# A change to a kernel

A Trainium2 kernel in Tile for eight cores. Each change is traced through the code before it is run; then its result is given, and at the end why.

## The inputs

From the reference program:

~~~python
kernel_name = 'mk_pixart_resid_d1_seqx_r8_8ba66b'
~~~

The reference program's inputs, by name, type and shape, before any split over the cores:

~~~text
x: bfloat16 [128, 64, 128]
cond_1024: bfloat16 [128, 128]
ctx_1024: bfloat16 [128, 64, 128]
L0_xcond_attn1_wq: bfloat16 [128, 1024]
L0_xcond_attn1_wk: bfloat16 [128, 1024]
L0_xcond_attn1_wv: bfloat16 [128, 1024]
L0_xcond_attn1_wo: bfloat16 [1024, 128]
L0_xcond_attn1_bo: bfloat16 [128]
L0_xcond_attn2_wq: bfloat16 [128, 1024]
L0_xcond_attn2_wk: bfloat16 [128, 1024]
L0_xcond_attn2_wv: bfloat16 [128, 1024]
L0_xcond_attn2_wo: bfloat16 [1024, 128]
L0_xcond_attn2_bo: bfloat16 [128]
L0_xcond_ff_w1: bfloat16 [128, 1024]
L0_xcond_ff_b1: bfloat16 [1024]
L0_xcond_ff_w2: bfloat16 [512, 128]
L0_xcond_ff_b2: bfloat16 [128]
L0_xcond_norm1_w: bfloat16 [128, 256]
L0_xcond_norm1_b: bfloat16 [256]
L0_xcond_norm2_w: bfloat16 [128, 256]
L0_xcond_norm2_b: bfloat16 [256]
L0_xcond_norm3_w: bfloat16 [128, 256]
L0_xcond_norm3_b: bfloat16 [256]
L0_ffn_wqkv: bfloat16 [24, 128]
L0_ffn_w1: bfloat16 [8, 704, 128]
L0_ffn_w2: bfloat16 [8, 128, 352]
~~~

## The kernel

This version passes the check below.

~~~python
import numpy as np
import concourse.bass as bass
import concourse.tile as tile
from concourse import mybir
from concourse.kernels.custom_comms import mesh
dt = mybir.dt
A = mybir.AluOpType
AF = mybir.ActivationFunctionType
AX = mybir.AxisListType
F32, F32R, F16, BF16, U32 = dt.float32, dt.float32r, dt.float16, dt.bfloat16, dt.uint32
NG, NE, NF = 4, 8, 352
EPS = 1e-5
WARM = 7
MSTART, PADG = 8, 0
ZMIN, ZMAX = 1e-20, 1e30
FO = (0, 128, 224)
def input_shard_spec():
    s = (("core_a", "core_b", "hbm"), None, None)
    return {"x": s, "ctx_1024": s, "cond_1024": s[:2]}
def kernel(tc, ins, outs):
    nc = tc.nc
    out = outs[0]
    W = {k[len("L0_xcond_"):]: v for k, v in ins.items() if k.startswith("L0_xcond_")}
    x, cond, ctx = ins["x"], ins["cond_1024"], ins["ctx_1024"]
    xf = x[:, :, :].rearrange("b s d -> (b s) d")
    cf = ctx[:, :, :].rearrange("b s d -> (b s) d")
    import contextlib
    st = contextlib.ExitStack()
    with st:
        cp = st.enter_context(tc.tile_pool(name="const", bufs=1))
        gp = st.enter_context(tc.tile_pool(name="grp", bufs=2))
        sp = st.enter_context(tc.tile_pool(name="small", bufs=3))
        pp = st.enter_context(tc.tile_pool(name="ps", bufs=8, space=bass.MemoryType.PSUM))
        BANKS = {'ye': 1, 'ps': 7}
        KIND = {"s": "moe", "ag": "moe", "z": "ye", "ye": "ye", "bad": "ye", "nT": "side", "m": "side", "sb": "side"}
        def psum(name="ps"):
            k = KIND.get(name, "ps")
            k = k if k in BANKS else "ps"
            return pp.tile([128, 512], F32, name=name, tag=k, bufs=BANKS[k])
        def const(shape, dtype, name):
            return cp.tile(shape, dtype, name=name)
        x0 = const([128, 8, 128], BF16, "x0")
        xr = xf.rearrange("(g p i) d -> p g i d", p=128, i=2)
        x0g = x0[:].rearrange("p (g i) d -> p g i d", i=2)
        nc.sync.dma_start(out=x0g[:, 0], in_=xr[:, 0])
        condT = const([128, 16], BF16, "condT")
        nc.scalar.dma_start_transpose(out=condT[:], in_=cond[:, :])
        def wload(name, eng, shape=None, ap=None):
            t = const(shape or [128, 1024], BF16, name)
            eng.dma_start(out=t[:], in_=ap if ap is not None else W[name][:, :])
            return t
        nw, nb, wts, rows = {}, {}, {}, {}
        def load_norm(i, eng):
            nw[i] = wload(f"norm{i}_w", eng, [128, 256])
            nb[i] = wload(f"norm{i}_b", eng, [128, 2], W[f"norm{i}_b"][:].rearrange("(h p) -> p h", p=128))
        def load_row(nm, eng):
            rows[nm] = const([128, 128], BF16, "r" + nm)
            eng.dma_start(out=rows[nm][:], in_=W[nm][:].partition_broadcast(128))
        nw[1] = wload("norm1_w", nc.sync, [128, 256])
        nb[1] = wload("norm1_b", nc.scalar, [128, 2], W["norm1_b"][:].rearrange("(h p) -> p h", p=128))
        wvr = gp.tile([128, 2, 1024], BF16, name="wvr", tag="P")
        def load_attn(i, what):
            for c in what:
                if c == "v":
                    nc.sync.dma_start(out=wvr[:, i - 1], in_=W[f"attn{i}_wv"][:, :])
                elif c == "o":
                    wts["o", i] = wload(f"attn{i}_wo", nc.sync, [128, 8, 128], W[f"attn{i}_wo"][:, :].rearrange("(hp p) d -> p hp d", p=128))
                else:
                    wts[c, i] = wload(f"attn{i}_w{c}", nc.sync)
        load_attn(1, "k")
        load_attn(1, "q")
        load_attn(1, "v")
        nc.scalar.dma_start(out=x0g[:, 1:], in_=xr[:, 1:])
        ctxT = const([128, 1024], BF16, "ctxT")
        KB = [const([128, 2, 8, 2, 64, 4], BF16, "KB0")]
        VB = [const([128, 2, 2, 4, 2, 64, 4], BF16, "VB0")]
        K2B = [KB[0][:, i].bitcast(F16) for i in range(2)]
        V2B = [VB[0][:, i].bitcast(F16) for i in range(2)]
        flat = lambda t: t[:].rearrange("p a b c k d -> p (a b c k d)").bitcast(F32)
        flat7 = lambda t: t[:].rearrange("p a b c d k e -> p (a b c d k e)").bitcast(F32)
        mhalf = const([128, 4], F32, "mhalf")
        nc.gpsimd.memset(mhalf[:], -0.5)
        io = sp.tile([128, 128], dt.int32, name="io", tag="ic", bufs=2)
        nc.gpsimd.iota(io[:], pattern=[[1, 128]], base=0, channel_multiplier=-1)
        ip = const([128, 1], dt.int32, "ip")
        nc.gpsimd.iota(ip[:], pattern=[[0, 1]], base=0, channel_multiplier=1)
        ic = sp.tile([128, 128], dt.int32, name="ic", tag="ic", bufs=2)
        nc.gpsimd.iota(ic[:], pattern=[[1, 128]], base=0, channel_multiplier=0)
        nc.vector.memset(flat(KB[0])[:, :2048], 0.0)
        ident = const([128, 128], F32, "ident")
        nc.vector.tensor_scalar(ident[:], io[:], 0, None, A.is_equal)
        nc.gpsimd.memset(flat(KB[0])[:, 2048:], 0.0)
        for i in range(WARM):
            wps = psum("warm")
            nc.tensor.matmul(wps[:], lhsT=KB[0][:, 0, 0].rearrange("p a k b -> p (a k b)")[:, :128],
                             rhs=KB[0][:, 0, 0].rearrange("p a k b -> p (a k b)"), start=True, stop=True)
        emb = {}
        def make_emb(i):
            if i > 1:
                yield
            ps = psum()
            for h in range(2):
                nc.tensor.matmul(ps[:, h * 16:h * 16 + 16], lhsT=nw[i][:, h * 128:h * 128 + 128], rhs=condT[:], start=True, stop=True)
            e = const([128, 2, 16], F32, f"emb{i}")
            b1 = const([128, 2], F32, f"embb{i}")
            nc.gpsimd.tensor_copy(b1[:], nb[i][:])
            nc.gpsimd.tensor_scalar(b1[:, 0:1], b1[:, 0:1], 1.0, None, A.add)
            for h in range(2):
                nc.vector.tensor_scalar(e[:, h, :], ps[:, h * 16:h * 16 + 16], b1[:, h:h + 1], None, A.add)
            emb[i] = e
            yield
        xl = const([128, 8, 128], F32, "xl")
        def ln_stats(src, n=2):
            mv = sp.tile([128, n, 2], F32, name="mv", tag=f"mv{n}", bufs=6 if n == 2 else 2)
            for i in range(n):
                s6 = sp.tile([128, 6], F32, name="s6", tag="s6")
                nc.vector.bn_stats(s6[:], src(i))
                nc.vector.bn_aggr(mv[:, i, :], s6[:])
            return mv
        def power(mv, mul, add, name):
            n = mv.shape[1]
            ve = sp.tile([128, n], F32, name="ve", tag=f"ve{n}", bufs=3 if n == 2 else 1)
            nc.gpsimd.tensor_scalar(ve[:], mv[:, :, 1], mul, add, A.mult, A.add)
            rs = sp.tile([128, n], F32, name=name, tag=f"{name}{n}", bufs=3 if n == 2 else 1)
            nc.gpsimd.tensor_tensor(rs[:], ve[:], mhalf[:, :n], A.pow)
            return rs
        def normed(i, src, mv, rs, name):
            n = sp.tile([128, 128], F32, name=name, tag="nrm", bufs=4)
            nc.vector.tensor_scalar(n[:], src, mv[:, i, 0:1], rs[:, i:i + 1], A.subtract, A.mult)
            return n
        def transpose2(tiles):
            ps = psum("nT")
            for i, n in enumerate(tiles):
                nc.tensor.transpose(ps[:, i * 128:(i + 1) * 128], n[:], ident[:])
            return ps
        def adaln(g, which, ps):
            e = emb[which]
            sc = e[:, 0, g * 4:g * 4 + 4]
            sh = e[:, 1, g * 4:g * 4 + 4]
            v = lambda ap: ap.rearrange("p (b q) -> p b q", b=4)
            t1 = sp.tile([128, 256], F32, name="t1", tag="t1", bufs=2)
            nc.vector.tensor_tensor(t1[:].rearrange("p (b q i) -> p b q i", b=4, i=2), ps[:, :256].rearrange("p (i b q) -> p b q i", i=2, b=4),
                                    sc[:, :, None, None].to_broadcast([128, 4, 32, 2]), A.mult)
            t2 = sp.tile([128, 256], F32, name="t2", tag="t2", bufs=2)
            nc.gpsimd.tensor_tensor(v(t2[:]), v(t1[:]), sh[:, :, None].to_broadcast([128, 4, 64]), A.add)
            hT = gp.tile([128, 2, 256], BF16, name="hT", tag="hT", bufs=4)
            st8["hT", which, g] = hT
            yield
            nc.scalar.copy(hT[:, 0, :], t2[:])
            nc.gpsimd.tensor_tensor(hT[:, 1, :], t2[:], hT[:, 0, :], A.subtract)
        def split(dst_hi, dst_lo, ps):
            nc.scalar.copy(dst_hi, ps)
            nc.vector.tensor_tensor(dst_lo, ps, dst_hi, A.subtract)
        def two(ap):
            return ap.rearrange("p (c q) -> p c q", c=2)
        wvp = {}
        def permute_wv(i, eng):
            wvp[i] = const([128, 2, 2, 64, 4], BF16, f"wvp{i}")
            wr = wvr[:, i - 1].rearrange("d (b a h x) -> d h b x a", b=2, a=4, h=2)
            for h2 in range(2):
                for hb in range(2):
                    eng.tensor_copy(wvp[i][:, h2, hb], wr[:, h2, hb])
        def wv_half(i, h2):
            return wvp[i][:, h2].rearrange("d b x a -> d (b x a)")
        def kperm(ap):
            return ap.rearrange("p c k b -> p c b k")
        def tile_of(ap, i):
            return ap.rearrange("p (q i) -> p i q", i=2)[:, i]
        def stat(ap):
            return ap.rearrange("p s k -> p (s k)")
        def add_rows(ps, *terms):
            for n, x_ in enumerate(terms):
                nc.tensor.matmul(ps[:, :128], lhsT=identb[:], rhs=x_, start=(n == 0), stop=False)
        st8 = {}
        late = []
        def flush():
            while late:
                late.pop()()
        def ln1(g):
            t0 = g * 2
            mv = ln_stats(lambda i: x0[:, t0 + i, :])
            r2 = power(mv, 1.0 + EPS, EPS * EPS, "r2")
            yield
            ns = [normed(i, x0[:, t0 + i, :], mv, r2, "n1") for i in range(2)]
            yield
            yield from adaln(g, 1, transpose2(ns))
            st8["mv", g] = mv
        def ln1b(g):
            t0 = g * 2
            mv = st8["mv", g]
            rs = power(mv, 1.0, EPS, "rs")
            yield
            for i in range(2):
                nc.gpsimd.tensor_scalar(xl[:, t0 + i, :], x0[:, t0 + i, :], mv[:, i, 0:1], rs[:, i:i + 1], A.subtract, A.mult)
        def lnx(which):
            def f(g):
                t0 = g * 2
                mv = ln_stats(lambda i: xl[:, t0 + i, :])
                rs = power(mv, 1.0, EPS, "rs")
                yield
                ns = [normed(i, xl[:, t0 + i, :], mv, rs, "n2") for i in range(2)]
                yield
                yield from adaln(g, which, transpose2(ns))
                yield
            return f
        def kq(which, g):
            one = which == 1
            dt_ = BF16 if one else F16
            n = 2 if one else 1
            Q = gp.tile([128, n, 8, 256], dt_, name="Q", tag="Q")
            Ks = gp.tile([128, n, 8, 64, 4], dt_, name="Ks", tag="Ks", bufs=1)
            kb, vb = (KB[0], VB[0]) if one else (K2B[g % 2], V2B[g % 2])
            st8["qkv", which, g] = (Q, kb, vb)
            for dst, w in ((Ks, wts["k", which]), (Q, wts["q", which])):
                if dst is Q or one:
                    hT = st8["hT", which, g]
                    rhs = [hT[:, 0, :], hT[:, 1, :]]
                else:
                    rhs = [ctxT[:, g * 256:g * 256 + 256]]
                for c in range(4):
                    ps = psum("qk")
                    for k in range(2):
                        hp = 2 * c + k
                        for r, x_ in enumerate(rhs):
                            nc.tensor.matmul(ps[:, k * 256:(k + 1) * 256], lhsT=w[:, hp * 128:(hp + 1) * 128], rhs=x_,
                                             start=(r == 0), stop=(r == len(rhs) - 1))
                    parts = [dst[:, hl, 2 * c:2 * c + 2] for hl in range(n)]
                    src = two(ps[:])
                    if dst is Ks:
                        parts = [kperm(p) for p in parts]
                        src = ps[:].rearrange("p (c b k) -> p c b k", c=2, b=4)
                    if one:
                        split(*parts, src)
                    else:
                        nc.scalar.copy(parts[0], src)
                    if dst is Ks and c == 3:
                        for hl in range(n):
                            for h2 in range(2):
                                pr = slice(h2 * 64, h2 * 64 + 64)
                                nc.sync.dma_start(out=kb[pr, hl, :, h2] if one else kb[pr, :, h2], in_=Ks[pr, hl])
                    yield
        def vv(which, g):
            one = which == 1
            n = 2 if one else 1
            Vs = gp.tile([128, n, 2, 2, 2, 256], BF16 if one else F16, name="Vs", tag="Vs", bufs=1)
            vb = st8["qkv", which, g][2]
            for h2 in range(2):
                for i in range(2):
                    ps = psum("v")
                    for hl in range(n):
                        l = st8["hT", 1, g][:, hl, i * 128:(i + 1) * 128] if one else ctxT[:, g * 256 + i * 128:g * 256 + i * 128 + 128]
                        nc.tensor.matmul(ps[:], lhsT=l, rhs=wv_half(which, h2), start=(hl == 0), stop=(hl == n - 1))
                    if one and i:
                        vf = sp.tile([128, 512], F32, name="vf", tag="vf", bufs=1)
                        nc.scalar.copy(vf[:], ps[:])
                        nc.scalar.copy(Vs[:, 0, h2, i], two(ps[:]))
                        nc.gpsimd.tensor_tensor(Vs[:, 1, h2, i], two(vf[:]), Vs[:, 0, h2, i], A.subtract)
                    elif one:
                        split(Vs[:, 0, h2, i], Vs[:, 1, h2, i], two(ps[:]))
                    else:
                        nc.scalar.copy(Vs[:, 0, h2, i], two(ps[:]))
                    yield
            def place():
                for j in range(2):
                    for h2 in range(2):
                        for hl in range(n):
                            dst = vb[h2 * 64:h2 * 64 + 64, hl, j, :, h2] if one else vb[h2 * 64:h2 * 64 + 64, j, :, h2]
                            nc.sync.dma_start(out=dst.rearrange("p c x a -> p c (x a)"),
                                              in_=Vs[j * 64:j * 64 + 64, hl, h2].rearrange("p i c x -> p (i c) x"))
            late.append(place)
        fin = const([128, 1032], BF16, "fin")
        fo = lambda t: slice(t * 128 + (8 if t > 1 else 0), t * 128 + (136 if t > 1 else 128))
        onesb = const([128, 1], BF16, "onesb")
        nc.gpsimd.memset(onesb[:], 1.0)
        def score(which, g, j):
            Q, kb, vb = st8["qkv", which, g]
            s = psum("s")
            b = slice(j * 64, j * 64 + 64)
            for hp in range(8):
                o = s[:, hp * 64:(hp + 1) * 64]
                if which == 1:
                    for n, (a, c) in enumerate(((0, 0), (0, 1), (1, 0))):
                        nc.tensor.matmul(o, lhsT=stat(kb[:, a, hp, :, :, j]), rhs=Q[:, c, hp, b], start=(n == 0), stop=(n == 2))
                else:
                    nc.tensor.matmul(o, lhsT=stat(kb[:, hp, :, :, j]), rhs=Q[:, 0, hp, b], start=True, stop=True)
            return s
        def pv(which, g, j, P):
            Q, kb, vb = st8["qkv", which, g]
            o = psum("o")
            for hp in range(8):
                rhs = P[:, j, hp * 64:(hp + 1) * 64]
                dst = o[:, hp * 64:(hp + 1) * 64]
                if which == 1:
                    for hl in range(2):
                        nc.tensor.matmul(dst, lhsT=stat(vb[:, hl, j % 2, j // 2 * 2 + hp // 4, :, :, hp % 4]), rhs=rhs, start=(hl == 0), stop=(hl == 1))
                else:
                    nc.tensor.matmul(dst, lhsT=stat(vb[:, j % 2, j // 2 * 2 + hp // 4, :, :, hp % 4]), rhs=rhs, start=True, stop=True)
            return o
        zr = const([128, 8, 32], F32, "zr")
        st8["exact"] = False
        def subtract_max(s, d):
            nc.vector.tensor_copy(d, s[:])
            mb = psum("mb")
            for c in range(4):
                cs = slice(c * 128, c * 128 + 128)
                tp = psum("tp")
                nc.tensor.transpose(tp[:, :128], d[:, cs], ident[:])
                m2 = sp.tile([128, 2], F32, name="m2", tag="ve2")
                nc.vector.tensor_reduce(m2[:], tp[:, :128].rearrange("p (s k) -> p s k", s=2), AX.X, A.max)
                mw = sp.tile([128, 128], F32, name="mw", tag="nrm", bufs=4)
                nc.vector.tensor_copy(mw[:].rearrange("p (s k) -> p s k", s=2), m2[:, :, None].to_broadcast([128, 2, 64]))
                nc.tensor.matmul(mb[:, cs], lhsT=mw[:], rhs=ident[:], start=True, stop=True)
            nc.vector.tensor_tensor(d, d, mb[:], A.subtract)
            return d
        def check_sums():
            z = zr[:].rearrange("p i c -> p (i c)")
            ok = sp.tile([128, 256], F32, name="ok", tag="ok", bufs=1)
            nc.gpsimd.tensor_scalar(ok[:], z, ZMAX, None, A.is_le)
            nc.vector.scalar_tensor_tensor(ok[:], z, ZMIN, ok[:], A.is_ge, A.mult)
            nc.vector.tensor_reduce(ok[:, 0:1], ok[:], AX.X, A.min)
            nc.gpsimd.tensor_scalar(fin[:, 256:264], ok[:, 0:1].to_broadcast([128, 8]), -1.0, 1.0, A.mult, A.add)
        def any_bad():
            ps = psum("bad")
            nc.tensor.matmul(ps[:1, :64], lhsT=onesb[:], rhs=allf[0][:, :, 256:264], start=True, stop=True)
            s_ = sp.tile([1, 1], F32, name="bs", tag="bs", bufs=1)
            nc.vector.tensor_reduce(s_[:], ps[:1, :64], AX.X, A.add)
            bi = sp.tile([1, 1], dt.int32, name="bi", tag="bi", bufs=1)
            nc.vector.tensor_scalar(bi[:], s_[:], 0.0, None, A.is_gt)
            return bi
        def scores(which, g, idx):
            e = gp.tile([128, 4, 512], F32R, name="e", tag="e")
            st8["e", which, g] = e
            exact = st8["exact"]
            zps = psum("z")
            def zmm(j):
                nc.tensor.matmul(zps[:], lhsT=selz[:, j, :], rhs=e[:, j, :], start=(j == 0), stop=(j == 3))
            for j in range(4):
                s = score(which, g, j)
                src = subtract_max(s, e[:, j, :].bitcast(F32)) if exact else s[:]
                nc.scalar.activation(e[:, j, :], src, AF.Exp, scale=0.125)
                if j:
                    zmm(j - 1)
                yield
            zmm(3)
            zs = sp.tile([8, 512], F32, name="zs", tag="zs", bufs=1)
            nc.scalar.copy(zs[:], zps[:8, :])
            nc.sync.dma_start(out=zr[:, idx, :], in_=zs[:].rearrange("r (c x) -> r c x", c=16))
            yield
        def values(which, g, idx):
            e = st8["e", which, g]
            zf = sp.tile([128, 32], F32, name="zf", tag="zf", bufs=2)
            zi = sp.tile([128, 2, 32], F32R, name="zi", tag="zi", bufs=2)
            nc.vector.reciprocal(zf[:], zr[:, idx, :])
            nc.vector.tensor_copy(zi[:, 0], zf[:])
            nc.vector.tensor_tensor(zi[:, 1], zf[:], zi[:, 0].bitcast(F32), A.subtract)
            r = rz[idx % 2]
            for h in range(2):
                nc.sync.dma_start(out=r[h * 8:h * 8 + 8, :].bitcast(F32).rearrange("r (c x) -> r c x", c=16), in_=zi[:, h].bitcast(F32))
            yield
            P = gp.tile([128, 4, 512], F16, name="P", tag="P")
            OT = gp.tile([128, 2, 8, 256], BF16, name="OT", tag="OT")
            def norm(j):
                rb = psum("rb")
                nc.tensor.matmul(rb[:], lhsT=selb[:, j, :], rhs=r[:], start=True, stop=True)
                nc.vector.tensor_tensor(P[:, j, :], e[:, j, :].bitcast(F32), rb[:], A.mult)
            def value(j):
                o = pv(which, g, j, P)
                ov = o[:].rearrange("p (h q) -> p h q", h=8)
                split(OT[:, 0, :, j * 64:j * 64 + 64], OT[:, 1, :, j * 64:j * 64 + 64], ov)
            def proj(i):
                ps = psum("y")
                w = wts["o", which]
                add_rows(ps, rows[f"attn{which}_bo"][:])
                for hp in range(8):
                    for hl in range(2):
                        nc.tensor.matmul(ps[:, :128], lhsT=tile_of(OT[:, hl, hp], i), rhs=w[:, hp, :],
                                         start=False, stop=(hp == 7 and hl == 1))
                nc.vector.tensor_tensor(xl[:, g * 2 + i, :], ps[:, :128], xl[:, g * 2 + i, :], A.add)
            norm(0)
            norm(1)
            yield
            value(0)
            norm(2)
            yield
            value(1)
            norm(3)
            yield
            value(2)
            yield
            value(3)
            yield
            proj(0)
            proj(1)
        def in_order(act):
            last = st8.get("act")
            if last is not None:
                tc.add_manual_dep(act.ins, last, mybir.DependencyInfo(mybir.DependencyClass.NoSync, mybir.DependencyReason.DATA),
                                  reason="few table loads")
            if "ordered" in st8:
                st8["act"] = act.ins.name
        def ffn(g):
            t0 = g * 2
            hT = st8["hT", 3, g]
            Fh = gp.tile([128, 2, 4, 256], BF16, name="Fh", tag="P")
            fs = []
            for c in range(4):
                ps = psum("u")
                for k in (1, 0):
                    for hl in range(2):
                        nc.tensor.matmul(ps[:, k * 256:(k + 1) * 256], lhsT=wts["ff1"][:, (k * 4 + c) * 128:(k * 4 + c + 1) * 128], rhs=hT[:, hl, :],
                                         start=(hl == 0), stop=(hl == 1))
                f = sp.tile([128, 256], F32, name="gl", tag="gl", bufs=6)
                in_order(nc.scalar.activation(f[:], ps[:, 256:], AF.Gelu, bias=wts["fb"][:, 4 + c:5 + c]))
                nc.vector.scalar_tensor_tensor(f[:], ps[:, :256], wts["fb"][:, c:c + 1], f[:], A.add, A.mult)
                fs.append(f)
                if c % 2 and g < 2:
                    yield
            if g >= 2:
                yield
            for c in range(4):
                nc.scalar.copy(Fh[:, 0, c, :], fs[c][:])
                (nc.gpsimd if c % 2 else nc.vector).tensor_tensor(Fh[:, 1, c, :], fs[c][:], Fh[:, 0, c, :], A.subtract)
                if c % 2:
                    yield
            for i in range(2):
                ps = psum("y")
                add_rows(ps, rows["ff_b2"][:], x0[:, t0 + i, :])
                for c in range(4):
                    for hl in range(2):
                        nc.tensor.matmul(ps[:, :128], lhsT=tile_of(Fh[:, hl, c], i), rhs=wts["ff2"][:, c, :],
                                         start=False, stop=(c == 3 and hl == 1))
                nc.vector.tensor_tensor(xl[:, t0 + i, :], ps[:, :128], xl[:, t0 + i, :], A.add)
                yield
        hN = const([128, 2, 1024], BF16, "hN")
        sw = const([128, 8, 8], F16, "sw")
        def gate(h):
            t0, n = h * 4, 4
            eng = nc.vector if h == 0 else nc.gpsimd
            mv = ln_stats(lambda i: xl[:, t0 + i, :], n)
            rs = power(mv, 1.0, EPS, "rs")
            yield
            ns = [normed(i, xl[:, t0 + i, :], mv, rs, "n4") for i in range(n)]
            yield
            gs = slice(h * 512, h * 512 + 512)
            ps = transpose2(ns)
            split(hN[:, 0, gs], hN[:, 1, gs], ps[:])
            yield
            mp = psum("m")
            for i in range(n):
                for hl in range(2):
                    nc.tensor.matmul(mp[:, i * 32:i * 32 + 32], lhsT=hN[:, hl, (t0 + i) * 128:(t0 + i) * 128 + 128], rhs=wts["wg"][:],
                                     start=(hl == 0), stop=(hl == 1))
            m = sp.tile([128, n, 32], F32, name="m", tag="m", bufs=1)
            nc.vector.tensor_copy(m[:], mp[:, :n * 32].rearrange("p (i c) -> p i c", i=n))
            yield
            B4 = [128, n, 8, 8]
            t4 = lambda nm: sp.tile(B4, F32, name=nm, tag="g" + nm, bufs=1)
            t3 = lambda nm, k, d=F32: sp.tile([128, n, k], d, name=nm, tag="g" + nm, bufs=1)
            pr, tn, dn = t4("pr"), t4("tn"), t4("dn")
            q, k_ = m[:, :, 0:8][:, :, :, None].to_broadcast(B4), m[:, :, 8:16][:, :, None, :].to_broadcast(B4)
            eng.tensor_tensor(pr[:], q, k_, A.mult)
            mx = t3("mx", 8)
            nc.vector.tensor_reduce(mx[:], pr[:], AX.X, A.max)
            yield
            eng.tensor_tensor(pr[:], pr[:], mx[:, :, :, None].to_broadcast(B4), A.subtract)
            nc.scalar.activation(tn[:], pr[:], AF.Tanh, scale=-0.5)
            yield
            eng.tensor_scalar(dn[:], tn[:], 1.0, None, A.add)
            w = 1 if h else 4
            for i in range(0, n, w):
                nc.vector.reciprocal(dn[:, i:i + w], dn[:, i:i + w])
                if h:
                    yield
            nc.vector.tensor_scalar(tn[:], dn[:], 2.0, -1.0, A.mult, A.add)
            yield
            eng.tensor_tensor(dn[:], tn[:], m[:, :, 24:32][:, :, None, :].to_broadcast(B4), A.mult)
            zz = t3("zz", 16)
            nc.vector.tensor_reduce(zz[:, :, :8], tn[:], AX.X, A.add)
            nc.vector.reciprocal(zz[:, :, :8], zz[:, :, :8])
            yield
            nc.vector.tensor_reduce(zz[:, :, 8:], dn[:], AX.X, A.add)
            lg = t3("lg", 8)
            nc.vector.tensor_tensor(lg[:], zz[:, :, :8], zz[:, :, 8:], A.mult)
            m8, i8 = t3("m8", 8), t3("i8", 8, U32)
            for i in range(n):
                nc.vector.max(m8[:, i], lg[:, i])
            for i in range(n):
                nc.vector.max_index(i8[:, i], m8[:, i], lg[:, i])
            yield
            i8f, sc = t3("i8f", 2), t3("sc", 2)
            eng.tensor_tensor(sc[:, :, 0], m8[:, :, 0], m8[:, :, 1], A.subtract)
            nc.scalar.activation(sc[:, :, 1], sc[:, :, 0], AF.Tanh, scale=0.5)
            eng.tensor_copy(i8f[:], i8[:, :, :2])
            s1 = sp.tile([128, n, 2, 8], F32, name="s1", tag="s1", bufs=1)
            nc.vector.tensor_tensor(s1[:], icf[:, None, None, :8].to_broadcast([128, n, 2, 8]), i8f[:, :, :, None].to_broadcast([128, n, 2, 8]), A.is_equal)
            yield
            eng.tensor_scalar(sc[:, :, 0], sc[:, :, 1], 0.5, 0.5, A.mult, A.add)
            eng.tensor_scalar(sc[:, :, 1], sc[:, :, 1], -0.5, 0.5, A.mult, A.add)
            eng.tensor_tensor(s1[:], s1[:], sc[:, :, :, None].to_broadcast([128, n, 2, 8]), A.mult)
            eng.tensor_tensor(sw[:, t0:t0 + n, :], s1[:, :, 0, :], s1[:, :, 1, :], A.add)
            yield
        def scaled(g):
            t0 = g * 2
            gs = slice(g * 256, g * 256 + 256)
            hs = gp.tile([128, 8, 256], BF16, name="hs", tag=("Q", "Q", "OT", "OT")[g])
            for e in range(0, NE, 2):
                ps = psum("sb")
                for k in range(2):
                    for i in range(2):
                        nc.tensor.matmul(ps[:, k * 256 + i * 128:k * 256 + i * 128 + 128],
                                         lhsT=sw[:, t0 + i, e + k:e + k + 1].to_broadcast([128, 128]), rhs=identb[:], start=True, stop=True)
                sb = sp.tile([128, 512], F16, name="sb", tag="sb", bufs=2)
                nc.scalar.copy(sb[:], ps[:])
                (nc.gpsimd if g else nc.vector).tensor_tensor(hs[:, e:e + 2, :], two(sb[:]), hN[:, 0, gs][:, None, :].to_broadcast([128, 2, 256]), A.mult)
                yield
            st8["hs", g] = hs
        def moe(g):
            gs = slice(g * 256, g * 256 + 256)
            py = psum("ye")
            def down(e, Hs):
                for i in range(2):
                    for c in range(3):
                        nc.tensor.matmul(py[:, i * 128:(i + 1) * 128], lhsT=Hs[:, c, i * 128:(i + 1) * 128],
                                         rhs=wts["w2"][:, c, e * 128:(e + 1) * 128],
                                         start=(e == 0 and i == 0 and c == 0), stop=(e == NE - 1 and i == 1 and c == 2))
            queue = []
            for e in range(NE):
                Hs = gp.tile([128, 3, 256], BF16, name="Hs", tag="Hs", bufs=3)
                for c in range(3):
                    ps = psum("ag")
                    for half, x_ in ((0, hN[:, 0, gs]), (1, st8["hs", g][:, e, :])):
                        o = e * 704 + half * 352 + FO[c]
                        nc.tensor.matmul(ps[:, half * 256:(half + 1) * 256], lhsT=wts["w1"][:, o:o + 128], rhs=x_, start=True, stop=True)
                    sa = sp.tile([128, 256], BF16, name="sa", tag="sa")
                    in_order(nc.scalar.activation(sa[:], ps[:, :256], AF.Silu))
                    nc.vector.tensor_tensor(Hs[:, c, :], ps[:, 256:], sa[:], A.mult)
                while queue:
                    down(*queue.pop(0))
                queue.append((e, Hs))
                yield
            down(*queue.pop(0))
            for i in range(2):
                t = g * 2 + i
                nc.vector.tensor_tensor(fin[:, fo(t)], py[:, i * 128:(i + 1) * 128], xl[:, t, :], A.add)
            yield
        of = out[:, :, :].rearrange("b s d -> (b s) d").rearrange("(r g p i) d -> p r g (i d)", r=8, g=4, p=128)
        kf = KB[0][:].rearrange("p a b c k d -> p (a b c k d)")
        vf = VB[0][:].rearrange("p a b c d k e -> p (a b c d k e)")
        allf = {g: (vf if g else kf)[:, o:o + 8 * n].rearrange("p (r f) -> p r f", r=8)
                for g, o, n in ((0, 0, 264), (1, 0, 256), (2, 2048, 256), (3, 4096, 256))}
        def send(g):
            a = allf[g]
            mesh.tile_mesh_allgather_device(tc, a, fin[:, g * 256 + 8 * (g > 0):g * 256 + 264], "R p f -> S p R f",
                                            replica_groups=[list(range(8))])
            nc.sync.dma_start(out=of[:, :, g], in_=a[:, :, :256])
        def run(gen, n=10 ** 6):
            for _ in range(n):
                if next(gen, "end") == "end":
                    return
        def sel(part, icf=None):
            if part == 0:
                ipf = const([128, 1], F32, "ipf")
                nc.vector.tensor_copy(ipf[:], ip[:])
                icf = const([128, 128], F32, "icf")
                nc.vector.tensor_copy(icf[:], ic[:])
                ph = const([128, 1], F32, "ph")
                nc.vector.tensor_scalar(ph[:], ipf[:], 64.0, None, A.is_ge)
                for j in range(4):
                    pj = const([128, 1], F32, f"pj{j}")
                    nc.vector.tensor_scalar(pj[:], ph[:], float(2 * j), None, A.add)
                    nc.vector.tensor_scalar(selz[:, j, :], icf[:], pj[:, 0:1], None, A.is_equal)
                st8["ipf"] = ipf
                return icf
            i7 = sp.tile([128, 1], dt.int32, name="i7", tag="i7", bufs=1)
            nc.vector.tensor_scalar(i7[:], ip[:], 7, None, A.bitwise_and)
            ip7 = st8["ip7"] = const([128, 1], F32, "ip7")
            nc.vector.tensor_copy(ip7[:], i7[:])
            ch = sp.tile([128, 128], F32, name="ch", tag="ch", bufs=1)
            nc.vector.tensor_scalar(ch[:], icf[:], 64.0, None, A.is_ge)
            for j in range(4):
                cj = sp.tile([128, 128], F32, name=f"cj{j}", tag="cj", bufs=1)
                nc.vector.tensor_scalar(cj[:], ch[:], float(2 * j), None, A.add)
                nc.vector.tensor_scalar(selb[:, j, :], cj[:], st8["ip7"][:, 0:1], None, A.is_equal)
            for i in range(2):
                t = const([128, 512], F32R, f"rz{i}")
                nc.vector.tensor_scalar(t[:].rearrange("p (a b) -> p a b", a=4), icf[:, None, :].to_broadcast([128, 4, 128]), 0.0, None, A.mult)
                rz.append(t)
        selz = const([128, 4, 128], F32R, "selz")
        selb = const([128, 4, 128], F32R, "selb")
        identb = const([128, 128], F16, "identb")
        rz = []
        man = contextlib.ExitStack()
        man.enter_context(tc.manual_schedule())
        l0, l1 = ln1(0), ln1(1)
        vbz = flat7(VB[0])
        zero_vb = lambda q: nc.gpsimd.memset(vbz[:, q * 1024:(q + 1) * 1024], 0.0)
        run(l0, 2)
        run(make_emb(1))
        zero_vb(0)
        run(l0)
        run(l1, 1)
        icf = sel(0)
        k0 = kq(1, 0)
        run(k0, 1)
        run(l1, 1)
        run(k0, 1)
        permute_wv(1, nc.gpsimd)
        run(k0, 2)
        run(l1, 1)
        load_row("attn1_bo", nc.sync)
        load_attn(1, "o")
        run(k0, 1)
        run(l1)
        run(k0)
        for q in range(1, 4):
            zero_vb(q)
        sel(1, icf)
        nc.gpsimd.tensor_copy(identb[:], ident[:])
        def loads(i):
            if i == 0:
                nc.sync.dma_start_transpose(out=ctxT[:], in_=cf)
                load_norm(2, nc.sync)
                load_row("attn2_bo", nc.sync)
                for c in "kvqo":
                    load_attn(2, c)
            elif i == 1:
                load_norm(3, nc.sync)
                load_row("ff_b2", nc.sync)
                wts["ff1"] = wload("ff_w1", nc.sync)
                ffb1 = wload("ff_b1", nc.sync, [128, 8], W["ff_b1"][:].rearrange("(c p) -> p c", p=128))
                wts["ff2"] = wload("ff_w2", nc.sync, [128, 4, 128], W["ff_w2"][:, :].rearrange("(c p) d -> p c d", p=128))
                wts["fbr"] = ffb1
            elif i == 2:
                wg = wts["wg"] = const([128, 32], BF16, "wg")
                for r in (0, 8):
                    nc.sync.dma_start_transpose(out=wg[:, 2 * r:2 * r + 16], in_=ins["L0_ffn_wqkv"][r:r + 16, :])
                wts["w1"] = const([128, NE * 704], BF16, "w1T")
                wts["w2"] = const([128, 3, NE * 128], BF16, "w2T")
            w1f = ins["L0_ffn_w1"][:, :, :].rearrange("e f d -> (e f) d")
            w2f = ins["L0_ffn_w2"][:, :, :].rearrange("e d f -> (e d) f")
            if i in (2, 3, 4, 5):
                q = i - 2
                nc.sync.dma_start_transpose(out=wts["w1"][:, q * 1408:(q + 1) * 1408], in_=w1f[q * 1408:(q + 1) * 1408, :])
            if i in (3, 4, 5):
                c = i - 3
                nc.sync.dma_start_transpose(out=wts["w2"][:, c, :], in_=w2f[:, FO[c]:FO[c] + 128])
            if i == 6:
                nc.gpsimd.memset(wts["w2"][:32, 2, :], 0.0)
        jobs = [(1, g) for g in range(4)] + [(2, g) for g in range(4)]
        lns = [ln1] * 4 + [lnx(2)] * 4 + [lnx(3)] * 4
        nil = lambda: iter(())
        old = last = nil()
        for i in range(8):
            S = scores(*jobs[i], i)
            V = vv(*jobs[i])
            K = kq(*jobs[i + 1]) if i < 7 else nil()
            L = lns[i + 2]((i + 2) % 4)
            if i == 1:
                run(make_emb(2))
                permute_wv(2, nc.gpsimd)
            if i == 2:
                run(make_emb(3))
                wts["fb"] = const([128, 8], F32, "fb")
                nc.gpsimd.tensor_copy(wts["fb"][:], wts["fbr"][:])
            run(S, 1)
            run(K, 1)
            run(S, 1)
            run(last)
            run(L, 1)
            run(K, 1)
            run(S, 1)
            run(K, 1)
            run(S, 1)
            run(old, 1)
            run(L, 1)
            run(S, 1)
            run(K, 1)
            run(V, 1)
            loads(i)
            if i == 7:
                break
            run(V, 1)
            run(L, 1)
            step = {"o": old, "K": K, "V": V, "L": L}
            for c in "oKLoKVLoKLKoVLVL":
                run(step[c], 1)
            if i < 4:
                run(ln1b(i))
            new = values(*jobs[i], i)
            run(new, 1)
            run(K)
            run(V)
            run(L)
            flush()
            old, last = new, old
        new = values(*jobs[7], 7)
        run(new, 1)
        man.close()
        st8["ordered"] = True
        def chain(*gens):
            for it in gens:
                yield from it
        def fast(it):
            while next(it, "end") != "end":
                next(it, "end")
                yield
        def urgent(gen):
            while True:
                with tc.high_priority():
                    r = next(gen, "end")
                if r == "end":
                    return
                yield
        def pad(n):
            for _ in range(n):
                yield
        gens = [old, V, L, ffn(0), chain(pad(2), ffn(1), urgent(gate(0)), urgent(fast(scaled(0)))), chain(pad(3), new),
                chain(pad(7), lns[10](2), ffn(2)), chain(pad(10), lns[11](3), ffn(3))]
        mo, mg, aux = None, 0, None
        tick = 0
        bi = None
        while gens or mg < 4:
            for it in list(gens):
                if next(it, "end") == "end":
                    gens.remove(it)
                    if it is V:
                        flush()
            if tick == 12:
                check_sums()
            if tick >= MSTART and mo is None and ("hs", mg) in st8:
                mo = moe(mg)
                if mg == 0:
                    gens += [chain(pad(2), scaled(1)), chain(pad(PADG), gate(1), pad(3), scaled(2), scaled(3))]
            if mo is not None and next(mo, "end") == "end":
                send(mg)
                if mg == 1:
                    bi = any_bad()
                mo, mg = None, mg + 1
            tick += 1
        flag = nc.values_load(bi[:1, :1], min_val=0, max_val=1)
        with tc.If(flag > 0):
            st8.clear()
            st8["exact"] = True
            nc.gpsimd.memset(flat(KB[0]), 0.0)
            nc.gpsimd.memset(flat7(VB[0]), 0.0)
            for i, (which, g) in enumerate(jobs):
                run(lns[i](g))
                if which == 1:
                    run(ln1b(g))
                run(kq(which, g))
                run(scores(which, g, i))
                run(vv(which, g))
                flush()
                run(values(which, g, i))
            for g in range(4):
                run(lns[8 + g](g))
                run(ffn(g))
                if g % 2:
                    run(gate(g // 2))
            for g in range(4):
                run(scaled(g))
                run(moe(g))
                send(g)
~~~

## The check

Each version is built for the chip and then run in the instruction-level simulator with its race detector on. The run must end, and the outputs must be finite and agree with the reference within bounds. A version can fail by a data race, a semaphore race, a deadlock, NaN or inf, wrong values, a read of memory that it has not written, or a refusal by the build. The simulator fills memory that was never written with NaN and refuses most reads of bytes that still belong to an earlier tile. Tile gives a tile its slot at its first write; tiles of one tag take their slots in the order in which the code first writes them, while other ready work may be reordered; a deadlock over slots is found when the kernel is built.

## Change 1, to the kernel above

~~~diff
--- before.py
+++ after.py
@@ -13,6 +13,7 @@
 WARM = 7
 MSTART, PADG = 8, 0
 ZMIN, ZMAX = 1e-20, 1e30
+VIA_DRAM = (3,)
 FO = (0, 128, 224)
 def input_shard_spec():
     s = (("core_a", "core_b", "hbm"), None, None)
@@ -31,6 +32,7 @@
         gp = st.enter_context(tc.tile_pool(name="grp", bufs=2))
         sp = st.enter_context(tc.tile_pool(name="small", bufs=3))
         pp = st.enter_context(tc.tile_pool(name="ps", bufs=8, space=bass.MemoryType.PSUM))
+        drp = st.enter_context(tc.tile_pool(name="dram", bufs=1, space=bass.MemoryType.DRAM))
         BANKS = {'ye': 1, 'ps': 7}
         KIND = {"s": "moe", "ag": "moe", "z": "ye", "ye": "ye", "bad": "ye", "nT": "side", "m": "side", "sb": "side"}
         def psum(name="ps"):
@@ -466,9 +468,8 @@
             nc.scalar.activation(tn[:], pr[:], AF.Tanh, scale=-0.5)
             yield
             eng.tensor_scalar(dn[:], tn[:], 1.0, None, A.add)
-            w = 1 if h else 4
-            for i in range(0, n, w):
-                nc.vector.reciprocal(dn[:, i:i + w], dn[:, i:i + w])
+            for i in range(0, n, 2):
+                nc.vector.reciprocal(dn[:, i:i + 2], dn[:, i:i + 2])
                 if h:
                     yield
             nc.vector.tensor_scalar(tn[:], dn[:], 2.0, -1.0, A.mult, A.add)
@@ -503,6 +504,19 @@
             t0 = g * 2
             gs = slice(g * 256, g * 256 + 256)
             hs = gp.tile([128, 8, 256], BF16, name="hs", tag=("Q", "Q", "OT", "OT")[g])
+            if g in VIA_DRAM:
+                dr = drp.tile([1, 2048], F16, name=f"dr{g}")
+                nc.sync.dma_start(out=dr[0, :].rearrange("(p i e) -> p i e", p=128, i=2), in_=sw[:, t0:t0 + 2, :])
+                sd = sp.tile([128, 2048], F16, name="sd", tag="sd", bufs=1)
+                nc.sync.dma_start(out=sd[:], in_=dr[0:1, :].to_broadcast([128, 2048]))
+                s4 = sd[:].rearrange("q (p i e) -> q e i p", i=2, e=8)
+                h4 = hN[:, 0, gs].rearrange("q (i p) -> q i p", i=2)
+                for e in range(0, NE, 2):
+                    nc.gpsimd.tensor_tensor(hs[:, e:e + 2, :].rearrange("q e (i p) -> q e i p", i=2), s4[:, e:e + 2],
+                                            h4[:, None].to_broadcast([128, 2, 2, 128]), A.mult)
+                    yield
+                st8["hs", g] = hs
+                return
             for e in range(0, NE, 2):
                 ps = psum("sb")
                 for k in range(2):
~~~

### Trace

1. The diff, hunk by hunk.
- `VIA_DRAM = (3,)`: a constant that selects g = 3.
- `drp`: a DRAM pool with bufs=1. It takes no SBUF or PSUM.
- `gate`: `dn` [128,4,8,8] is inverted in two slices of two for both halves. Before, h=0 used one slice of four and h=1 four slices of one. Tag `gdn` is unchanged.
- `scaled(3)`: `sw[:, 6:8, :]` goes by DMA to `dr` [1,2048] F16, then is broadcast into `sd` [128,2048] F16 (new tag `sd`, bufs=1, pool `sp`). Four gpsimd multiplies then write `hs` (tag `OT`). The `sb` PSUM tile and the scalar copy are not used for this g.

2. The reciprocal slices. With n = 4, `range(0, 4, 2)` gives i = 0 and 2, so the slices are 0:2 and 2:4. All four rows are inverted exactly once. For h=1 there are now two yields instead of four. The following `tensor_scalar(tn[:], dn[:], ...)` comes after both slices in generator order and reads the same tile, so Tile tracks the dependency. `gate(1)` finishes two ticks earlier. This step closes.

3. Who writes `sw[:, 6:8]`? `gate(1)` has t0 = 4 and writes `sw[:, 4:8, :]` in its last `eng.tensor_tensor`. `scaled(3)` stands after `gate(1)` in the same chain, with `pad(3)` and `scaled(2)` between them. In the If block, `gate(g // 2)` for g = 3 also runs before `scaled(3)`. The bytes exist, and the read is of a tracked tile.

4. Element order through DRAM. The first DMA stores element (p,i,e) at p*16 + i*8 + e. The source has 128 rows of 16 contiguous halves, because `sw` is [128,8,8] and two tiles are adjacent. Total: 128*16 = 2048, which fills `dr`. At p=0,i=0,e=0 the offset is 0; at p=64,i=1,e=3 it is 1035; at p=127,i=1,e=7 it is 2047. The broadcast gives every partition of `sd` all 2048 values. `s4` reads q,e,i,p with steps 1 (e), 8 (i) and 16 (p). The output column in `hs` is i*128+p. `hN[:, 0, gs]` uses i*128+p as well, because `transpose2` places tile i at columns i*128. The old path put `sw[p, t0+i, e+k]` at the same column, through the identity matmul. The values agree.

5. Can the second DMA overtake the first? The Trainium skill (DMA: Bandwidth & Descriptors) states that two DMAs on one queue are not ordered and that the second must wait for the first's completion semaphore. Here `dr` is a pool tile, so its write and read are recorded and Tile emits that wait. The source repeats elements through a step of 0, which the same skill allows. The destination names each element once. No race follows.

6. Operand legality. The multiply has shapes [128,2,2,128] on all three operands, one partition dimension and three free ones. All are in SBUF, so gpsimd may take them. F16 times BF16 into BF16 is the mix the old line used. Neither DMA casts, so sync is a legal issuer. The slice e:e+2 runs over 0:2, 2:4, 4:6, 6:8, which is all eight experts.

7. Ordering of slots. `hs` for g=3 is first written by the first multiply, still after `scaled(2)` in the chain, so the `OT` order is unchanged. `sd` is used once in the main flow and once in the If block, and both times its readers finish without needing a later tile. No cycle of slots appears.

8. SBUF space. The new tag adds 2048*2 = 4096 bytes per partition. Does it fit? All three SBUF pools stay open together. Const pool: `x0` 2048, `condT` 32, norm weights and biases 1632, six attention weights 12288, `ctxT` 2048, `KB0` and `VB0` 32768, `mhalf` and `ip` 64, `ident` 512, emb and embb 480, `xl` 4096, `wvp` 4096, `fin` 2080, `onesb` 32, `zr` 1024, the ipf/icf/ph/pj/ip7 group 736, `rz` 4096, `selz` and `selb` 4096, `identb` 256, rows 768, ff1/b1/ff2/fb 3136, `wg` 64, `w1T` 11264, `w2T` 6144, `hN` 4096, `sw` 128. The sum is 97984.

9. Group pool: P 8192, hT 4096, Q 16384, Ks 8192, Vs 8192, e 16384, OT 16384, Hs 4608. The sum is 82432.

10. Small pool: ic 1024; mv, s6, ve, rs and r2 tags 704; nrm 2048; t1 and t2 4096; vf 2048; ok 1024; bs and bi 64; zs 2048; zf and zi 768; gl 6144; m 512; pr, tn, dn 3072; mx, zz, lg, m8, i8, i8f, sc 832; s1 256; sb 2048; sa 1536; i7, ch, cj 1056. The sum is 29280.

11. Before the change: 97984 + 82432 + 29280 = 209696. The Trainium skill (SBUF — State Buffer) gives 224 KiB less a 16 KiB descriptor scratch, that is 229376 − 16384 = 212992. The passing kernel has 3296 bytes left, which agrees with its passing. With `sd` the total is 213792, over by 800 bytes. Does any tag give this back? `sb` is still used by g = 0, 1 and 2, so its 2048 bytes stay. `sd` has its own tag and shares with nothing. The DRAM pool frees no SBUF. The excess stands, unless the padding of small tiles to 32 bytes is less than counted; that padding is about 0.9 KB in all, so the margin is thin.

12. Weighing. The dataflow through `dr` and `sd` is right in order, layout and engine rules, and no race or slot cycle was found. The only fault is the pool total, which would be met at build on every schedule. The forecast is a refusal for lack of SBUF space, with doubt from the 800-byte margin.

Verdict before the run: the build refuses it (chance of passing: 30 in 100).

### Result

The version was refused by the build.

~~~text
ValueError: Not enough space for pool "small" with 32.59375 kb per partition, max_allocated=0 in MemoryType.SB. There was 31.65625 kb per partition left
Pool allocated at kernel.py:38
~~~

## Trying a fix

Step 11 found it. Pool `small` needs 32.59375 kb (29280 + 4096 = 33376 bytes) with 31.65625 kb (32416) left: 960 bytes over, not 800. `sd` can leave `small`; group tag `Ks` has 8192 bytes, and nothing reads the last `Ks` after its placing DMAs.

~~~diff
--- before.py
+++ after.py
@@ -508,5 +508,5 @@
                 dr = drp.tile([1, 2048], F16, name=f"dr{g}")
                 nc.sync.dma_start(out=dr[0, :].rearrange("(p i e) -> p i e", p=128, i=2), in_=sw[:, t0:t0 + 2, :])
-                sd = sp.tile([128, 2048], F16, name="sd", tag="sd", bufs=1)
+                sd = gp.tile([128, 2048], F16, name="sd", tag="Ks", bufs=1)
                 nc.sync.dma_start(out=sd[:], in_=dr[0:1, :].to_broadcast([128, 2048]))
                 s4 = sd[:].rearrange("q (p i e) -> q e i p", i=2, e=8)
~~~

Pool `small` returns to 29280 bytes, 3136 under its limit, and `Ks` keeps its 8192, since `sd` needs 4096. The new risk is a slot wait: `sd` waits for the reads of the last `kq(2, 3)`, and `kq` in the If block waits for the four multiplies; neither needs a later tile, so no cycle. The DRAM tile and the four-dimensional multiply have not yet run and are the remaining doubt. Chance of passing: 85 in 100.

The patched version was refused by the build.

~~~text
[INTERNAL_ERROR] [NCC_INLA001] Unhandled exception with message: === BIR verification failed ===
Reason: Instruction output is consumed by FP32r matmult I-4452 but is not rounded to FP32r
Instruction: I-4363
Opcode: TensorCopy
Instruction Source: (TensorCopy: I-4363)Source Kernel "test_kernel:timed_kernel"File "kernel.py",line 304
~~~

### A second try, on top of the first

The space fault is gone: the build now gets as far as verification, and the message shown is another one. It names a TensorCopy at line 304, which by count is `nc.vector.tensor_copy(d, s[:])` in `subtract_max`. There `d` is `e[:, j, :].bitcast(F32)`, so raw fp32 scores go into the F32R tile `e`, whose slices `zmm` feeds to an FP32r matmult (likely I-4452). The `Exp` activation rewrites the slice before `zmm`, yet the verifier ties the copy to it; the later subtract writes `e` unrounded too. No line of the change touches this, and why the unpatched kernel passed is not shown. One repair is to keep fp32 intermediates out of `e`. Tag `vf` already has a [128, 512] F32 slot, unused inside `scores`, and costs no space.

~~~diff
--- before.py
+++ after.py
@@ -339,5 +339,5 @@
             for j in range(4):
                 s = score(which, g, j)
-                src = subtract_max(s, e[:, j, :].bitcast(F32)) if exact else s[:]
+                src = subtract_max(s, sp.tile([128, 512], F32, name="vf", tag="vf", bufs=1)[:]) if exact else s[:]
                 nc.scalar.activation(e[:, j, :], src, AF.Exp, scale=0.125)
                 if j:
~~~

The only compute write left into `e` is the activation in F32R, so neither the copy nor the subtract can be tied to an FP32r matmult. The total stays at 29280 bytes in `small`. The one `vf` slot is released after each activation, before the next `j` and before `vv`, so no slot cycle arises. The doubt is what brought the message out, and whether another F32R operand, such as the `rz` tiles filled through a bitcast DMA, is named next. Chance of passing: 66 in 100.

The patched version passed the check.

The last run confirms that the build, the DRAM path and the slices of two `reciprocal` rows pass together in the simulator; it was not run on a chip. The patch cures the fault for the check, since no fp32 intermediate enters `e` any more. In the If block the one `vf` slot makes each copy wait for the previous activation. The second patch changes no arithmetic: the values that reach `zmm` are the same, and what changes is that the verifier's rule is met. The patched path is taken only in the If block, and nothing printed shows that the run entered it, so for that line the pass shows the build. Not confirmed are I-4452 as `zmm` and why the same copy passed in the first kernel.

## Why change 1 failed

A tag is reserved at its largest tile times its `bufs`, and a pool whose tags exceed what is left is refused. This rule comes from the code and the first message. Before the change `small` held only tags that fitted, with 3136 bytes to spare; the new tag `sd` needs 4096, which is 960 too many. The DRAM pool `drp` and the sliced `reciprocal` add no SBUF.

The second message gives another rule, here for a TensorCopy: an output that the verifier ties to an FP32r matmult must be rounded to FP32r. In the If block `subtract_max` wrote through an F32 view of the F32R tile `e`. The `Exp` activation rewrites each slice in F32R before `zmm` reads it, so the data was rounded there in any case. The first kernel has the same lines and passed, so the refusal does not depend on these lines alone. What brought it out after the first try is not shown; the change does not edit them.

On a chip. The build refuses this version, so no program exists and nothing reaches a chip.

The trace in hindsight. The forecast was right about the refusal. Step 11 decided it, resting on the sums of steps 8 to 10; its sum for `small` holds to the byte.

Step 11 is false in its margins. "3296 bytes left" is 32416 − 29280 = 3136, and "over by 800 bytes" is 960. The trace left 212992 − 97984 − 82432 = 32576 bytes for `small`, where the message has 32416. Nothing printed explains those 160 bytes.

Step 12 called the pool total "the only fault". With the space mended, the build still refused the version, over the F32R tile `e`, which the trace did not look at. The data path of steps 3 to 7 did not run in the failing version. It ran in the patched version, which keeps it with `sd` in the `Ks` slot, and agreed with the reference.

To carry over. When a change adds a tile under a new tag to an SBUF pool of a nearly full kernel, add up every pool in bytes, with small tiles padded, and compare the free space with the new tag's size. Count the new tag's size times its `bufs`. Check too whether the tile could lie in a slot of an existing tag that is large enough. If the build then names an output that an FP32r matmult consumes unrounded, look for writes through an F32 view of an F32R tile, and give the fp32 intermediate a tile of its own.
